# A change to a kernel

A Trainium2 kernel in raw Bass. Each change is traced through the code before it is run; then its result is given, and at the end why.

## The inputs

From the reference program:

~~~python
kernel_name = 'mk_xattn_ffn_d4_seqx_r8_9ecff3'
~~~

The reference program's inputs, by name, type and shape:

~~~text
x: float32 [16, 64, 128]
ctx_1024: float32 [16, 64, 128]
fside_1x16xSxS2_0: float32 [1, 16, 64, 64]
mask_BxS2_if0: int32 [16, 64]
mask_Bx1xSxS2_ik1: int32 [16, 1, 64, 64]
L0_xattn_Wq: float32 [128, 128]
L0_xattn_bq: float32 [128]
L0_xattn_Wk: float32 [128, 128]
L0_xattn_bk: float32 [128]
L0_xattn_Wv: float32 [128, 128]
L0_xattn_bv: float32 [128]
L0_xattn_Wo: float32 [128, 128]
L0_xattn_bo: float32 [128]
L0_ffn_gate_w: float32 [128, 8]
L0_ffn_gate_b: float32 [8]
L0_ffn_rw1: float32 [8, 128, 256]
L0_ffn_rb1: float32 [8, 256]
L0_ffn_rw2: float32 [8, 128, 256]
L0_ffn_rb2: float32 [8, 256]
L0_ffn_rw3: float32 [8, 256, 128]
L0_ffn_rb3: float32 [8, 128]
L0_ffn_sw1: float32 [2, 128, 256]
L0_ffn_sb1: float32 [2, 256]
L0_ffn_sw2: float32 [2, 128, 256]
L0_ffn_sb2: float32 [2, 256]
L0_ffn_sw3: float32 [2, 256, 128]
L0_ffn_sb3: float32 [2, 128]
L1_xattn_wqg: float32 [128]
L1_xattn_bqg: float32 [128]
L1_xattn_wkg: float32 [128]
L1_xattn_bkg: float32 [128]
L1_xattn_wvg: float32 [128]
L1_xattn_bvg: float32 [128]
L1_xattn_wql: float32 [128]
L1_xattn_bql: float32 [128]
L1_xattn_wkl: float32 [128]
L1_xattn_bkl: float32 [128]
L1_xattn_wvl: float32 [128]
L1_xattn_bvl: float32 [128]
L1_xattn_wp: float32 [128]
L1_xattn_bp: float32 [128]
L1_ffn_weight_q: int8 [128, 128]
L1_ffn_weight_scale: float32 [128]
L1_ffn_bias: float32 [128]
L2_xattn_Wk: float32 [128, 128]
L2_xattn_bk: float32 [128]
L2_xattn_Wv: float32 [128, 128]
L2_xattn_bv: float32 [128]
L2_xattn_Wq: float32 [128, 128]
L2_xattn_bq: float32 [128]
L2_xattn_Woff: float32 [80, 128]
L2_xattn_boff: float32 [80]
L2_xattn_Wo: float32 [128, 128]
L2_xattn_bo: float32 [128]
L2_ffn_scores: float32 [512, 8]
L2_ffn_expert_weights: float32 [512, 2]
L2_ffn_expert_indices: int32 [512, 2]
L2_ffn_w1: float32 [8, 128, 512]
L2_ffn_w2: float32 [8, 512, 128]
L2_ffn_bias: float32 [128]
L3_xattn_W_q: float32 [128, 128]
L3_xattn_b_q: float32 [128]
L3_xattn_W_k: float32 [128, 128]
L3_xattn_b_k: float32 [128]
L3_xattn_W_v: float32 [128, 128]
L3_xattn_b_v: float32 [128]
L3_xattn_W_o: float32 [128, 128]
L3_xattn_b_o: float32 [128]
L3_ffn_w_gate: float32 [384, 128]
L3_ffn_w_up: float32 [384, 128]
L3_ffn_w_down: float32 [128, 384]
~~~

## The kernel

This version passes the check below. Parts that the changes do not touch are left out, as marked.

~~~python
from contextlib import ExitStack
import numpy as np
import concourse.bass as bass
from concourse import mybir
P = 128
B, S, D = 16, 64, 128
T = B * S
NT = T // P
H, HD = 16, 8
NK = 5
NE, NSH, TOPK, FH = 8, 2, 2, 256
FF2, T2 = 512, 512
# ... lines 13 to 22 left out
AX = mybir.AxisListType
# ... lines 24 to 38 left out
C_IOTA = C_REF + S
C_ONES = C_IOTA + NE
C_END = C_ONES + 64
def shape_constants():
# ... lines 43 to 47 left out
    c[:, C_NEGM] = -(p % S)
    c[:, C_REF:C_REF + S] = ((p % S) % NK - 3)[:, None] + np.arange(S)[None, :]
    c[:, C_IOTA:C_IOTA + NE] = np.arange(NE)
    ones = c[:, C_ONES:C_ONES + 64].reshape(P, 2, 4, HD)
    for par in range(2):
        for h2 in range(2):
            ones[S * h2:S * h2 + S, par, 2 * par + h2] = 1.0
    c[:, C_ONES:C_ONES + 64] = ones.reshape(P, 64)
    return c
def row_picks():
    c = np.zeros((P, 26, P), np.float32)
    for b in range(2):
        for r in range(20):
            for part in range(3):
                c[S * b + 20 * part + r, r, S * b:S * b + S] = 1.0
                for g in range(2):
                    c[S * b + 20 * g + r, 20 + 3 * g + part, S * b + 20 * part + r] = 1.0
    return c.reshape(P, 26 * P)
def over(ap, axis, n):
    wide = ap.unsqueeze(axis)
    shape = list(wide.shape)
    shape[axis] = n
    return wide.broadcast_to(shape)
def build(nc, A, out):
    ctx = ExitStack()
    with ctx:
# ... lines 74 to 77 left out
        V, G, PE, AC = nc.vector, nc.gpsimd, nc.tensor, nc.scalar
# ... lines 79 to 82 left out
        woff = sb("woff", [P, 2, S])
# ... lines 84 to 91 left out
        kexp = sb("kexp", [P, B * 4 * S])
# ... lines 93 to 95 left out
        ps = ctx.enter_context(nc.psum_tensor("ps", [P, 8, 512], F32))
# ... lines 97 to 110 left out
        def dve_mark(ins):
            chained["dve"] += 1
            ins.then_inc(dve_chain, 1)
            return chained["dve"]
# ... lines 115 to 163 left out
        def layernorm(feature_major=True):
# ... lines 165 to 168 left out
            def _(dve):
# ... lines 170 to 182 left out
                for j in range(ON_DVE):
                    ins = V.tensor_scalar(h_tm[:, j, :], x_tm[:, j, :], mv[:, j, 0:1], rstd[:, j:j + 1],
                                          ALU.subtract, ALU.mult)
# ... lines 186 to 202 left out
            if feature_major:
                @block.tensor
                def _(pe):
                    if n == 0:
                        pe.wait_ge(const_in, 16)
                    for k in range(2):
# ... lines 209 to 212 left out
                        for j in range(4):
                            ins = PE.transpose(ps[:, 4 + k, 128 * j:128 * j + 128], h_tm[:, 4 * k + j, :], ident)
                        ins.then_inc(tr_ready, 1)
                n_fm[0] += 1
        def all_stats(tiles=range(NT)):
# ... lines 218 to 236 left out
        seen_scale = arena[:, 7168:7680].rearrange("p (j k) -> p j k", j=NT)
        seen_bias = l2buf[:].rearrange("p (j h k) -> p j h k", j=NT, h=H)
        def keys_values(n, layer, wk, wv, bq, bk, bv, masked, work, banks, ready, before_dve=None, keys=None):
# ... lines 240 to 256 left out
            def expand_keys(dve):
                dve.wait_ge(k_sb, 2)
                for k in range(2):
                    src = over(k_fm[:, 512 * k:512 * k + 512].rearrange("p (b k) -> p b k", b=8), 2, 4)
                    hm = over(over(const[:, C_HM:C_HM + 4], 2, S), 1, 8)
# ... lines 262 to 289 left out
            def _(pe):
# ... lines 291 to 296 left out
                for k in range(0 if keys else 2):
                    PE.matmul(ps[:, 6 + k, :], mat(wk), ctx_fm[:, 512 * k:512 * k + 512],
# ... lines 299 to 301 left out
                for g in range(4):
                    if g >= nb:
                        pe.wait_ge(v_sb, g - nb + 1)
                    for b in range(4):
                        for h2 in range(2):
                            ins = PE.matmul(ps[64 * h2:64 * h2 + 64, banks[g % nb], 128 * b:128 * b + 128],
                                            ctx_fm[:, (4 * g + b) * S:(4 * g + b + 1) * S], mat(wv),
                                            start=True, stop=True)
                    ins.then_inc(v_ps, 1)
            @block.scalar
            def _(act):
                ready(act)
                act.wait_ge(cols_in, 16)
                for k in range(0 if keys else 2):
                    act.wait_ge(k_ps, k + 1)
                    AC.activation(k_fm[:, 512 * k:512 * k + 512], ps[:, 6 + k, :], ACT.Identity,
                                  bias=col(bk)).then_inc(k_sb, 1)
            if before_dve is not None:
                before_dve()
            if not masked:
                block.scalar(spread_values)
            @block.vector
            def _(dve):
                ready(dve)
                dve.wait_ge(const_in, 16)
                dve.wait_ge(cols_in, 16)
                V.tensor_scalar(bqs[:, int(masked):int(masked) + 1], col(bq), 1.0 if masked else SCALE, None,
                                ALU.mult).then_inc(bq_ok, 1)
                if not masked:
                    expand_keys(dve)
                    for g in range(4):
                        evacuate(dve, g)
            if masked:
                return (kx_ready, vx_ready, bq_ok, guard), (evacuate, guard_keys, expand_keys, guard_values, spread_values, v_sb)
            return kx_ready, vx_ready, bq_ok, guard
        def attention(n, layer, wq, wo, bo, prepared, masked, bm_ready=None):
            kx_ready, vx_ready, bq_ok, guard = prepared
            s = lambda name: sem(f"{layer}_{name}")
            prob = [arena[:, 1024 * i:1024 * i + 1024] for i in range(3)]
            pT = [arena[:, 3072 + 1024 * i:4096 + 1024 * i] for i in range(2)]
            mx = arena[:, 6144:6144 + 32].rearrange("p (i h) -> p i h", i=2)
            rb = arena[:, 6208:6208 + 128]
            ones = const[:, C_ONES:C_ONES + 64].rearrange("p (t m) -> p t m", t=2)
            q_ps, q_sb = s("q_ps"), s("q_sb")
            q_ok, mx_ready, clean = (s("q_ok"), s("max"), s("clean")) if masked else (None, None, None)
            sc_ready, sc_read, sub_ready, exp_ready = s("scores"), s("scores_read"), s("less_max"), s("exp")
            ptT_ready, pt_ready = s("probsT"), s("probsT_sb")
            o_ready, rb_ready = s("o_ps"), s("sums")
            of_ready, y_ready, y_added = s("o_fm"), s("y"), s("y_added")
            @block.tensor
            def _(pe):
                if layer == "L3":
                    pe.wait_ge(x_done, n)
                for k in range(2):
                    wait_h_fm(pe, k if masked else 1)
                    PE.matmul(ps[:, 6 + k, :], mat(wq), h_fm[:, 512 * k:512 * k + 512],
                              start=True, stop=True).then_inc(q_ps, 1)
            @block.scalar
            def _(act):
                act.wait_ge(bq_ok, 1)
                for k in range(2):
                    act.wait_ge(q_ps, k + 1)
                    AC.activation(q_fm[:, 512 * k:512 * k + 512], ps[:, 6 + k, :], ACT.Identity,
                                  bias=bqs[:, int(masked):int(masked) + 1], scale=1.0 if masked else SCALE)\
                        .then_inc(q_sb, 1)
            @block.vector
            def _(dve):
                if masked:
                    for k in range(2):
                        dve.wait_ge(q_sb, k + 1)
                        guard(q_fm[:, 512 * k:512 * k + 512], 512, arena[:, 0:3072])
                        V.sem_inc(q_ok, 1)
                wait_h_tm(dve)
                dve.wait_ge(rows_in, 16)
                dve_link(V.tensor_tensor(x_tm[:], x_tm[:], over(row(bo), 1, NT), ALU.add))
            @block.tensor
            def _(pe):
                pe.wait_ge(q_ok if masked else q_sb, 1 if masked else 2)
                pe.wait_ge(kx_ready, 1)
                def scores(t):
# ... lines 382 to 391 stand in the diff
                        if g % 2 == 1:
                            ins.then_inc(sc_ready, 1)
                scores(0)
                for t in range(NT + 3):
                    if t + 1 < NT:
                        scores(t + 1)
                    if 0 <= t - 1 < NT:
                        j = t - 1
                        pe.wait_ge(clean if masked else exp_ready, j + 1)
                        for k in range(2):
                            if j >= 1:
                                pe.wait_ge(pt_ready, 2 * (j - 1) + k + 1)
                            for c in range(4):
                                ins = PE.transpose(ps[:, 4 + k, 128 * c:128 * c + 128],
                                                   prob[j % 3][:, (4 * k + c) * 128:(4 * k + c + 1) * 128], ident)
                            ins.then_inc(ptT_ready, 1)
                    if 0 <= t - 2 < NT:
                        j = t - 2
                        pe.wait_ge(pt_ready, 2 * j + 2)
                        if j == 0:
                            pe.wait_ge(vx_ready, 4)
                        else:
                            pe.wait_ge(of_ready, j)
                        for b in range(2):
                            for c in range(8):
                                g = c // 2
                                PE.matmul(ps[32 * g:32 * g + 32, 6, 64 * b:64 * b + 64], vx[:, 2 * j + b, c, :],
                                          pT[j % 2][:, 128 * c + 64 * b:128 * c + 64 * b + 64],
                                          start=(c % 2 == 0), stop=(c % 2 == 1))
                        for c in range(8):
                            ins = PE.matmul(ps[32 * (c // 2):32 * (c // 2) + 32, 6, 128:256], ones[:, c % 2, :],
                                            pT[j % 2][:, 128 * c:128 * c + 128], start=(c % 2 == 0), stop=(c % 2 == 1))
                        ins.then_inc(o_ready, 1)
                    if 0 <= t - 3 < NT:
                        j = t - 3
                        pe.wait_ge(of_ready, j + 1)
                        if j >= 1:
                            pe.wait_ge(y_added, j)
                        PE.matmul(ps[:, 7, 0:128], o_fm[:, j * P:j * P + P], mat(wo), start=True, stop=True)\
                            .then_inc(y_ready, 1)
            @block.scalar
            def _(act):
                for t in range(NT + 2):
                    if t < NT:
                        act.wait_ge(sub_ready, t + 1)
                        AC.activation(prob[t % 3], prob[t % 3], ACT.Exp).then_inc(exp_ready, 1)
                    if 0 <= t - 1 < NT:
                        j = t - 1
                        if j >= 2:
                            act.wait_ge(o_ready, j - 1)
                        for k in range(2):
                            act.wait_ge(ptT_ready, 2 * j + k + 1)
                            AC.activation(pT[j % 2][:, 512 * k:512 * k + 512], ps[:, 4 + k, :], ACT.Copy)\
                                .then_inc(pt_ready, 1)
            if masked:
                @block.gpsimd
                def _(pool):
                    for j in range(NT):
                        pool.wait_ge(mx_ready, j + 1)
                        pr3 = prob[j % 3].rearrange("p (h k) -> p h k", h=H)
                        G.tensor_tensor(pr3, pr3, over(mx[:, j % 2], 2, S), ALU.subtract).then_inc(sub_ready, 1)
            @block.vector
            def _(dve):
                if masked:
                    dve.wait_ge(bm_ready, NT)
                for t in range(NT + 5):
                    if t < NT:
                        pr = prob[t % 3].rearrange("p (g h k) -> p g h k", g=4, h=4)
# ... lines 460 to 466 stand in the diff
                                dve.wait_ge(sc_ready, 2 * t + g + 1)
                                V.tensor_tensor(pr[:, 2 * g:2 * g + 2], sc[g], over(over(seen_scale[:, t], 1, 4), 1, 2), ALU.mult)\
                                    .then_inc(sc_read, 1)
                            dve.wait_ge(sc_read, 2 * t + 2)
                            dve_link(V.tensor_tensor(pr3, pr3, seen_bias[:, t], ALU.add))
                            if t >= 2:
                                dve.wait_ge(sub_ready, t - 1)
                            V.tensor_reduce(mx[:, t % 2], pr3, AX.X, ALU.max).then_inc(mx_ready, 1)
                        else:
                            marks = []
                            for g in range(2):
                                dve.wait_ge(sc_ready, 2 * t + g + 1)
                                if g == 0 and t >= 1:
                                    dve.wait_ge(sc_read, 2 * t)
                                marks.append(dve_mark(V.tensor_reduce(mx4[:, 2 * g:2 * g + 2], sc[g], AX.X, ALU.max)))
                            for g in range(2):
                                dve.wait_ge(dve_chain, marks[g])
                                V.tensor_tensor(pr[:, 2 * g:2 * g + 2], sc[g], over(mx4[:, 2 * g:2 * g + 2], 3, S), ALU.subtract)\
                                    .then_inc(sc_read, 1)
                            dve.wait_ge(sc_read, 2 * t + 2)
                            V.sem_inc(sub_ready, 1)
                    if 0 <= t - 1 < NT and masked:
                        j = t - 1
                        dve.wait_ge(exp_ready, j + 1)
                        V.tensor_scalar(prob[j % 3], prob[j % 3], 0.0, None, ALU.max).then_inc(clean, 1)
                    if 0 <= t - 3 < NT:
                        j = t - 3
                        dve.wait_ge(o_ready, j + 1)
                        if masked:
                            dve_link(V.tensor_scalar(rb, ps[:, 6, 128:256], 1.0, None, ALU.max))
                            V.reciprocal(rb, rb).then_inc(rb_ready, 1)
                        else:
                            V.reciprocal(rb, ps[:, 6, 128:256]).then_inc(rb_ready, 1)
                        dve.wait_ge(rb_ready, j + 1)
                        V.tensor_tensor(o_fm[:, j * P:j * P + P], ps[:, 6, 0:128], rb, ALU.mult).then_inc(of_ready, 1)
                    if 0 <= t - 4 < NT:
                        j = t - 4
                        dve.wait_ge(y_ready, j + 1)
                        V.tensor_tensor(x_tm[:, j], x_tm[:, j], ps[:, 7, 0:128], ALU.add).then_inc(y_added, 1)
                    if 0 <= t - 5 < NT:
                        dve.wait_ge(y_added, t - 4)
                        ins = tile_stats(t - 5)
                dve_link(ins)
                V.sem_inc(x_done, 1)
        l0 = keys_values(0, "L0", "L0_xattn_Wk", "L0_xattn_Wv", "L0_xattn_bq", "L0_xattn_bk", "L0_xattn_bv",
                         False, arena[:, 0:5120], (0, 1, 2, 3), lambda eng: None, layernorm)
        attention(0, "L0", "L0_xattn_Wq", "L0_xattn_Wo", "L0_xattn_bo", l0, False)
        def moe0(n):
            s = lambda name: sem(f"moe0_{name}")
            lg_ps, lg_read, gates_ok, gT_ps, gT_ok = s("logits"), s("logits_read"), s("gates"), s("gatesT"), s("gatesT_sb")
            shifted, powered = s("less_max"), s("exp")
            by_ps, by_read = s("bias_ps"), s("bias_added")
            up_ps, silu_ok, glu_ok, y_ps, y_added = s("up_ps"), s("silu"), s("glu"), s("y_ps"), s("y_added")
            lin_ps = s("lin_ps")
            lg = arena[:, 0:64].rearrange("p (j e) -> p j e", j=NT)
            pr = arena[:, 64:128].rearrange("p (j e) -> p j e", j=NT)
            t1 = arena[:, 128:192].rearrange("p (j e) -> p j e", j=NT)
            t2 = arena[:, 192:256].rearrange("p (j e) -> p j e", j=NT)
            first = arena[:, 256:320].rearrange("p (j e) -> p j e", j=NT)
            m8 = arena[:, 320:328]
            back = arena[:, 328:336]
            gates = arena[:, 336:336 + NT * NQ].rearrange("p (j e) -> p j e", j=NT)
            gT = arena[0:NQ, 512:512 + T]
            silu = arena[:, 2048:2048 + 1024].rearrange("p (k t) -> p k t", k=2)
            glu = arena[:, 4096:4096 + 2048].rearrange("p (i k t) -> p i k t", i=2, k=2)
            units = [(e, half) for e in range(NQ) for half in range(2)]
            def bias_col(which, e, k):
                i = NC_EXP + which * 2 * NQ + 2 * e + k
                return cols[:, i:i + 1]
            @block.tensor
            def _(pe):
                pe.wait_ge(moe0_in, 96)
                wait_h_fm(pe)
                for j in range(NT):
                    ins = PE.matmul(ps[:, 6, NE * j:NE * j + NE], h_fm[:, j * P:j * P + P], gate_w[:],
                                    start=True, stop=True)
                ins.then_inc(lg_ps, 1)
            @block.scalar
            def _(act):
                act.wait_ge(shifted, 1)
                AC.activation(pr, t1, ACT.Exp).then_inc(powered, 1)
            def pick_first(src, dst):
                dve_link(V.tensor_reduce(m8, src, AX.X, ALU.max))
                dve_link(V.tensor_tensor(t2, src, over(m8, 2, NE), ALU.is_equal))
                dve_link(V.tensor_tensor(t2, t2, over(back, 1, NT), ALU.mult))
                dve_link(V.tensor_reduce(m8, t2, AX.X, ALU.max))
                dve_link(V.tensor_tensor(dst, t2, over(m8, 2, NE), ALU.is_equal))
            @block.vector
            def _(dve):
                V.tensor_scalar(back, const[:, C_IOTA:C_IOTA + NE], -1.0, float(NE), ALU.mult, ALU.add)
                V.memset(gates, 1.0 / NSH)
                dve.wait_ge(moe0_in, 96)
                dve.wait_ge(lg_ps, 1)
                dve_link(V.tensor_tensor(lg, ps[:, 6, 0:64].rearrange("p (j e) -> p j e", j=NT),
                                         over(gate_b[:], 1, NT), ALU.add))
                dve_link(V.tensor_reduce(m8, lg, AX.X, ALU.max))
                V.tensor_tensor(t1, lg, over(m8, 2, NE), ALU.subtract).then_inc(shifted, 1)
                dve.wait_ge(powered, 1)
                dve_link(V.tensor_reduce(m8, pr, AX.X, ALU.add))
                dve_link(V.reciprocal(m8, m8))
                dve_link(V.tensor_tensor(pr, pr, over(m8, 2, NE), ALU.mult))
                pick_first(pr, first)
                dve_link(V.scalar_tensor_tensor(out=t1, in0=first, scalar=-2.0, in1=pr, op0=ALU.mult, op1=ALU.add))
                dve_link(V.tensor_tensor(lg, first, pr, ALU.mult))
                pick_first(t1, first)
                dve_link(V.tensor_tensor(first, first, pr, ALU.mult))
                V.tensor_tensor(gates[:, :, 0:NE], lg, first, ALU.add).then_inc(gates_ok, 1)
            @block.tensor
            def _(pe):
                def up(u):
                    e, half = units[u]
                    t = slice(512 * half, 512 * half + 512)
                    for k in range(2):
                        if u >= 1:
                            pe.wait_ge(silu_ok, 2 * (u - 1) + k + 1)
                        PE.matmul(ps[:, k, :], w1[:, e, P * k:P * k + P], h_fm[:, t], start=True, stop=True)\
                            .then_inc(up_ps, 1)
                    for k in range(2):
                        if u >= 1:
                            pe.wait_ge(glu_ok, 2 * (u - 1) + k + 1)
                        PE.matmul(ps[:, 2 + k, :], w2[:, e, P * k:P * k + P], h_fm[:, t], start=True, stop=True)\
                            .then_inc(lin_ps, 1)
                def down(u):
# ... lines 590 to 593 left out
                    for t in range(4):
                        for k in range(2):
                            ins = PE.matmul(ps[:, 4 + u % 2, P * t:P * t + P], glu[:, u % 2, k, P * t:P * t + P],
# ... lines 597 to 600 left out
                for u in range(len(units)):
                    if u >= 1 and u + 1 < len(units):
                        up(u + 1)
                    if u == 1:
                        pe.wait_ge(gates_ok, 1)
                        for k in range(2):
                            for j in range(4):
                                ins = PE.transpose(ps[0:NQ, 6 + k, P * j:P * j + P], gates[:, 4 * k + j, :], ident)
                            ins.then_inc(gT_ps, 1)
                        pe.wait_ge(gT_ok, 2)
                        for k in range(2):
                            for j in range(4):
                                ins = PE.matmul(ps[:, 6 + k, P * j:P * j + P],
# ... lines 614 to 678 left out
        def input_scales(dve):
            dve.wait_ge(ffn3_in, 48)
            dve_link(V.tensor_reduce(wsc[:], blocks, AX.X, ALU.max, apply_absolute_value=True))
# ... lines 682 to 684 left out
            dve_link(V.tensor_reduce(sinv[:], mask_sb[:], AX.X, ALU.add))
            dve_link(V.tensor_scalar(sign[:], sinv[:], -1.0, float(S - 1), ALU.mult, ALU.add))
# ... lines 687 to 693 left out
        mask_sb = sb("mask_sb", [P, NT, S], I32)
# ... lines 695 to 700 left out
        def _(sp):
            sp.dma_start(l2buf[:, 0:26 * P], A["picks"]).then_inc(picks_in, 16)
            for b in range(2):
                sp.dma_start(mask_sb[S * b:S * b + S],
                             A["mask"].rearrange("(j b) s -> b j s", b=2)[b].partition_broadcast(S)).then_inc(mask_in, 16)
# ... lines 706 to 735 left out
        def keys_values_l2(pe, banks):
# ... lines 737 to 740 left out
            for bank in banks:
# ... lines 742 to 744 left out
                PE.matmul(at_ps.rearrange("p (j c) -> p j c", j=2), one, bkv, start=True, stop=False)
                for i in range(2):
                    j = 2 * bank + i
                    ins = PE.matmul(at_ps[:, 256 * i:256 * i + 256], ctx_fm[:, P * j:P * j + P], wkv,
                                    start=False, stop=(i == 1))
                ins.then_inc(kv_ps, 1)
        def keys_values_l2_blocks(act, banks):
            act.wait_ge(cleared, KV_CLEAR)
            for bank in banks:
                act.wait_ge(kv_ps, bank + 1)
                for b in range(2):
                    r = slice(S * b, S * b + S)
# ... lines 757 to 760 left out
        def channel_attention(n):
# ... lines 762 to 780 left out
            def _(pe):
                pe.wait_ge(wq_ok, 1)
                pe.wait_ge(x_done, n)
                for k, (bank, c0, c1) in enumerate(weight_banks):
                    if k == 2:
                        pe.wait_ge(wT_ok, 1)
                    for c in range(c0, c1):
                        ins = PE.transpose(ps[:, bank, P * (c - c0):P * (c - c0) + P], wn[:, c, :], ident)
                    ins.then_inc(wT_ps, 1)
                for i in range(sets):
                    pe.wait_ge(kg_ok, 2 * i + 2)
                    pe.wait_ge(q_ok, i + 1)
                    for b in range(B):
                        r = slice(S * (b % 2), S * (b % 2) + S)
                        for h in range(4):
                            c = slice(32 * h, 32 * h + 32)
                            ins = PE.matmul(ps[c, 2 * i + b % 2, 32 * (b // 2):32 * (b // 2) + 32], qa[r, i, b // 2, c], ka[r, i, b // 2, c],
# ... lines 798 to 803 left out
                for j in range(NT):
                    for half in range(2):
                        b = 2 * j + half
                        for i in range(sets):
                            ins = PE.matmul(ps[S * half:S * half + S, 4 + j // 4, P * (j % 4):P * (j % 4) + P],
                                            va[:, i, S * b:S * b + S], ab[:, B * i + NT * half + j, :],
# ... lines 810 to 813 left out
            def _(dve):
                for i in range(sets):
                    mi = slice(B * i, B * i + B)
                    dve.wait_ge(s_ps, i + 1)
                    sc = ps[:, 2 * i:2 * i + 2, 0:256].rearrange("p b (m e) -> p b m e", e=32)
                    pair = lambda v: v.rearrange("p (b m) -> p b m", b=2)
                    dve_link(V.tensor_reduce(pair(m32[:, mi]), sc, AX.X, ALU.max))
                    V.tensor_tensor(at[:, mi].rearrange("p (b m) e -> p b m e", b=2), sc,
                                    over(pair(m32[:, mi]), 3, 32), ALU.subtract).then_inc(sub_ok, 1)
                    dve.wait_ge(e_ok, i + 1)
                    dve_link(V.tensor_reduce(m32[:, mi], at[:, mi], AX.X, ALU.add))
# ... lines 825 to 859 left out
        def int8_linear(n):
# ... lines 861 to 874 left out
            def _(dve):
# ... lines 876 to 879 left out
                dve_link(V.tensor_reduce(am, h_tm[:], AX.X, ALU.max, apply_absolute_value=True))
# ... lines 881 to 896 left out
            def _(pe):
# ... lines 898 to 900 left out
                for j in range(NT):
                    ins = PE.transpose(tp[:, P * j:P * j + P], xq[:, j], ident_b[:])
                ins.then_inc(xT_ps, 1)
                pe.wait_ge(xT_ok, 1)
                for k in range(2):
                    for j in range(4):
                        i = 4 * k + j
                        ins = PE.matmul(ps[:, 2 + k, P * j:P * j + P], xT[:, P * i:P * i + P], wq8b[:],
                                        start=True, stop=True)
                    ins.then_inc(y_ps, 1)
                for k in range(2):
                    PE.matmul(ps[:, k, :], mat("L3_xattn_W_k"), ctx_fm[:, 512 * k:512 * k + 512],
# ... lines 913 to 920 left out
        def deformable(n):
# ... lines 922 to 937 left out
            sc = v4[:, 2752:2752 + 320].rearrange("p (i r b) -> p i r b", i=2, b=2)
# ... lines 939 to 951 left out
            def _(pe):
                for k in range(2):
                    wait_h_fm(pe, k)
                    PE.matmul(ps[:, 6 + k, :], mat("L2_xattn_Wq"), h_fm[:, 512 * k:512 * k + 512],
# ... lines 956 to 958 left out
                for g in range(2):
                    for b in range(2):
                        ins = PE.matmul(ps[S * b:S * b + S, 2 + g, :], woff[:, g, :], qv[:, :, b, :], start=True, stop=True)
                    ins.then_inc(off_ps, 1)
                pe.wait_ge(l3_keys[1], 2)
                for j in range(NT):
                    for b in range(2):
                        c = (j // 2) * 256 + P * b
                        ins = PE.matmul(ps[S * (j % 2):S * (j % 2) + S, c // 512, c % 512:c % 512 + P],
                                        h_fm[:, P * j + S * b:P * j + S * b + S], mat("L2_xattn_Wq"), start=True, stop=True)
# ... lines 969 to 971 left out
            def move(pe, k):
# ... lines 973 to 976 left out
                for i in range(3):
                    ins = PE.matmul(ps[:, 3, c], picks_b[:, 20 + 3 * (hg % 2) + i, :], parts[hg // 2][:, i, c],
# ... lines 979 to 999 left out
            def positions(eng, E, link, g, pairs, done):
                c = slice(S * pairs.start, S * pairs.stop)
                o, t = off[g][:, c], t1[g][:, c]
                def jq(v):
                    return v.rearrange("p (j q) -> p j q", q=S)
                eng.wait_ge(off_sb, g + 1)
                eng.wait_ge(scales_ok, 2)
                ref = over(const[:, C_REF:C_REF + S], 1, pairs.stop - pairs.start)
                sg, iv = over(sign[:, pairs], 2, S), over(sinv[:, pairs], 2, S)
# ... lines 1009 to 1012 left out
                link(E.tensor_tensor(o, o, t, ALU.subtract))
# ... lines 1014 to 1017 left out
                link(E.tensor_scalar(o, o, float(S) / (S - 1), -0.5, ALU.mult, ALU.add))
                link(E.tensor_copy(parts[g][:, 0, c], o))
                link(E.tensor_tensor(t, o, parts[g][:, 0, c], ALU.subtract))
                link(E.tensor_copy(parts[g][:, 1, c], t))
                E.tensor_tensor(parts[g][:, 2, c], t, parts[g][:, 1, c], ALU.subtract).then_inc(done, 1)
# ... lines 1023 to 1041 left out
            def _(pe):
                def broadcast(u, c):
# ... lines 1044 to 1047 left out
                    for i in range(2):
                        ins = PE.matmul(ps[:, m % 3, 256 * i:256 * i + 256], picks_b[:, 2 * c + i, :],
                                        ixm[:, hg, 256 * half:256 * half + 256], start=True, stop=True)
                    ins.then_inc(bc_ps, 1)
                def sample(w):
# ... lines 1053 to 1058 left out
                    for par in range(2):
                        j = 4 * half + 2 * i + par
                        for hl in range(4):
                            ins = PE.matmul(ps[32 * hl:32 * hl + 32, 4 + par, 0:NK * S], kvc[:, j, 4 * hg + hl, :],
                                            hats[:, u % 2, NK * hl:NK * hl + NK, S * (2 * i + par):S * (2 * i + par) + S],
                                            start=True, stop=True)
                    ins.then_inc(smp_ps, 1)
                def turn(w):
# ... lines 1067 to 1071 left out
                    for k in range(NK):
                        for h0, h1 in (((0, 2), (2, 4)) if k == 2 else ((0, 4),)):
                            at = 4 * k + h0
                            ins = PE.matmul(ps[:, 6 + at // 10, 32 * (at % 10):32 * (at % 10 + h1 - h0)], smp[:, w % 2, k, :],
# ... lines 1076 to 1099 left out
                for jp in range(4):
                    for b in range(2):
                        ins = PE.transpose(ps[:, jp // 2, 256 * (jp % 2) + P * b:256 * (jp % 2) + P * b + P],
# ... lines 1103 to 1105 left out
                for k in range(2):
                    pe.wait_ge(cT_ok, k + 1)
                    for i in range(4):
                        j = 4 * k + i
                        ins = PE.matmul(ps[:, 2 + k, P * i:P * i + P], o_fm[:, P * j:P * j + P], mat("L2_xattn_Wo"),
# ... lines 1111 to 1113 left out
            def _(act):
# ... lines 1115 to 1128 left out
                def exponentials(hg):
                    act.wait_ge(sc_ok, hg + 1)
                    AC.activation(sc[:, hg % 2], sc[:, hg % 2], ACT.Exp).then_inc(e_ok, 1)
                def to_sbuf(w):
# ... lines 1133 to 1135 left out
                    AC.activation(smp[:, w % 2, :, 0:S], ps[:, 4, 0:NK * S].rearrange("p (k q) -> p k q", k=NK), ACT.Copy)\
# ... lines 1137 to 1176 left out
            def _(dve):
# ... lines 1178 to 1181 left out
                def to_sbuf(w):
# ... lines 1183 to 1185 left out
                    V.tensor_copy(smp[:, w % 2, :, S:P], ps[:, 5, 0:NK * S].rearrange("p (k q) -> p k q", k=NK))\
                        .then_inc(smp_sb, 1)
                def multiply(w):
# ... lines 1189 to 1193 left out
                    pr = prod[:, w % 2]
                    V.tensor_tensor(pr.rearrange("p (k r) c -> p k r c", k=2), src,
                                    qx[:, hg % 2, 20 * jp:20 * jp + 20].rearrange("p (k r) c -> p k r c", k=2),
                                    ALU.mult).then_inc(prod_ok, 1)
                def add_up(w):
                    hg, jp, pr = w // 4, w % 4, prod[:, w % 2]
                    dve.wait_ge(prod_ok, w + 1)
                    dve_link(V.tensor_reduce(sc[:, hg % 2, 20 * jp:20 * jp + 20, :],
                                             pr.rearrange("p r (b d) -> p r b d", b=2), AX.X, ALU.add))
                def by_point(hg):
                    v = sc[:, hg % 2].rearrange("p (i k h) b -> p i (h b) k", i=4, k=NK)
                    return v, lambda t: t.rearrange("p (i c) -> p i c", i=4)
                def softmax(hg):
                    v, ic = by_point(hg)
                    dve_link(V.tensor_reduce(ic(mx), v, AX.X, ALU.max))
                    V.tensor_tensor(v, v, over(ic(mx), 3, NK), ALU.subtract).then_inc(sc_ok, 1)
                def context(hg):
                    v, ic = by_point(hg)
                    dve.wait_ge(e_ok, hg + 1)
                    dve_link(V.tensor_reduce(ic(rs), v, AX.X, ALU.add))
# ... lines 1214 to 1218 left out
                    dve_link(V.tensor_tensor(values, values, over(sc[:, hg % 2].rearrange("p r b -> p (r b)"), 2, HD), ALU.mult))
                    V.tensor_reduce(cxn[:, :, hg], sv[:, hg % 2].rearrange("p (i k h) c -> p i (h c) k", i=4, k=NK),
                                    AX.X, ALU.add).then_inc(c_ok, 1)
# ... lines 1222 to 1258 left out
        def moe2(n, beside_experts, beside_gelu):
# ... lines 1260 to 1299 left out
            def _(pe):
                wait_h_fm(pe)
                pe.wait_ge(moe2_in, 64)
                def up(e):
                    for k in range(4):
# ... lines 1305 to 1308 left out
                        PE.matmul(ps[:, k, :], m2w1[:, e, P * k:P * k + P], h_fm[:, 0:T2], start=True, stop=True)\
                            .then_inc(up_ps, 1)
                def down(e):
# ... lines 1312 to 1314 left out
                    for j in range(4):
                        for k in range(4):
                            ins = PE.matmul(ps[:, 4 + e % 2, P * j:P * j + P], hid[:, e % 2, k, P * j:P * j + P],
# ... lines 1318 to 1333 left out
        if LAST >= 6:
# ... lines 1335 to 1346 left out
            def _(sp):
                sp.wait_ge(x_done, 5)
                sp.dma_start(masks, A["attn_mask"].rearrange("(j p) k -> p j k", p=P)).then_inc(bias_in, 16)
                for b in range(2):
                    sp.dma_start(bias[S * b:S * b + S].rearrange("p (h k) -> p h k", h=H),
# ... lines 1352 to 1358 left out
            def beside_experts(dve, e):
# ... lines 1360 to 1368 left out
                if e == 3:
# ... lines 1370 to 1376 left out
                    V.tensor_scalar(seen_scale, seen, SCALE, None, ALU.mult)
# ... lines 1378 to 1398 left out
        def ffn3(n):
# ... lines 1400 to 1416 left out
            X, GT, UP, GS, OUT = range(5)
# ... lines 1418 to 1420 left out
            def all_max(dve, i):
                dve.wait_ge(all_ps, i + 1)
                dve_link(V.tensor_reduce(top, ps[:, 7, 0:P], AX.X, ALU.max))
# ... lines 1424 to 1429 left out
            def _(pe):
                def maximum(m):
                    pe.wait_ge(col_ok, m + 1)
                    PE.matmul(ps[:, 7, 0:P], amax.broadcast_to([P, P]), ident, start=True, stop=True).then_inc(all_ps, 1)
                maximum(X)
                pe.wait_ge(wT_ok, 3)
                for i, c0 in ((0, 0), (1, 3)):
                    for c in range(NCH):
                        for k in range(2):
# ... lines 1439 to 1443 left out
                            PE.matmul(ps[:, m % 4, :], wT[:, c0 + c, :], h_fm[:, 512 * k:512 * k + 512],
# ... lines 1445 to 1448 left out
                for k in range(2):
                    for j in range(4 * k, 4 * k + 4):
                        if j % 2 == 0:
                            pe.wait_ge(o_ok, min(j // 2 + 1, 3))
                        for c in range(NCH):
                            ins = PE.matmul(ps[:, k, P * (j % 4):P * (j % 4) + P],
# ... lines 1455 to 1478 left out
            def _(dve):
                V.memset(magic, MAGIC)
                V.memset(real[:, X:X + 1], 1.0 / 32767.0)
                wait_h_tm(dve)
                V.tensor_reduce(amax, h_tm[:].rearrange("p j d -> p (j d)"), AX.X, ALU.max, apply_absolute_value=True)\
                    .then_inc(col_ok, 1)
                all_max(dve, X)
                wait_h_fm(dve)
                marks = []
                for k in range(2):
                    v = h_fm[:, 512 * k:512 * k + 512]
                    marks.append(dve_mark(V.tensor_scalar(v, v, inv[:, X:X + 1], MAGIC, ALU.mult, ALU.add)))
                for k in range(2):
                    v = h_fm[:, 512 * k:512 * k + 512]
                    dve.wait_ge(dve_chain, marks[k])
                    V.tensor_scalar(v, v, -MAGIC, None, ALU.add).then_inc(x_ok, 1)
                for i in (GT, UP):
                    ins = V.tensor_scalar(real[:, i:i + 1], scl[:, X:X + 1], 1.0 / 32767.0, None, ALU.mult)
                dve_link(ins)
                def maxima(i):
                    for c in range(6):
                        dve.wait_ge(mm_sb, 6 * i + c + 1)
                        ins = V.tensor_reduce(cm[:, c:c + 1], (gate, up)[i][:, 512 * c:512 * c + 512], AX.X, ALU.max,
                                              apply_absolute_value=True)
                    dve_link(ins)
                    V.tensor_reduce(amax, cm[:, 0:6], AX.X, ALU.max).then_inc(col_ok, 1)
                maxima(0)
                all_max(dve, GT)
                mark = dve_mark(V.tensor_scalar(chunk(gate, 0), chunk(gate, 0), inv[:, GT:GT + 1], MAGIC, ALU.mult, ALU.add))
                for c in range(NCH):
                    after = mark
                    if c + 1 < NCH:
                        mark = dve_mark(V.tensor_scalar(chunk(gate, c + 1), chunk(gate, c + 1), inv[:, GT:GT + 1], MAGIC,
# ... lines 1512 to 1519 left out
                for c in range(NCH):
# ... lines 1521 to 1523 left out
                    ins = V.tensor_reduce(cm[:, c:c + 1], chunk(gate, c), AX.X, ALU.max, apply_absolute_value=True)
# ... lines 1525 to 1527 left out
                V.tensor_reduce(amax, cm[:, 0:NCH], AX.X, ALU.max).then_inc(col_ok, 1)
# ... lines 1529 to 1533 left out
                for c in range(NCH):
# ... lines 1535 to 1537 left out
                    ins = V.tensor_reduce(cm[:, c:c + 1], chunk(up, c), AX.X, ALU.max, apply_absolute_value=True)
# ... lines 1539 to 1541 left out
                V.tensor_reduce(amax, cm[:, 0:NCH], AX.X, ALU.max).then_inc(col_ok, 1)
# ... lines 1543 to 1572 left out
def kernel(**inputs):
# ... lines 1574 to 1584 left out
    woff = np.zeros((P, 2, S), np.float32)
    boff = np.zeros((2, S, 2), np.float32)
# ... lines 1587 to 1593 left out
    send = {
# ... lines 1595 to 1607 left out
        "attn_mask": a["mask_Bx1xSxS2_ik1"].reshape(T, S),
# ... lines 1609 to 1623 left out
    return r.results[0]["out_x"].reshape(B, S, D)
~~~

## The check

Each version is built for the chip and then run in the instruction-level simulator with its race detector on. The run must end, and the outputs must be finite and agree with the reference within bounds. A version can fail by a data race, a semaphore race, a deadlock, NaN or inf, wrong values, a read of memory that it has not written, or a refusal by the build. The simulator fills memory that was never written with NaN and refuses most reads of bytes that still belong to an earlier tile.

## Change 1, to the kernel above

~~~diff
--- before.py
+++ after.py
@@ -382,10 +382,10 @@
                     if masked and t == NT // 2:
                         pe.wait_ge(q_ok, 2)
                     for g in range(4):
-                        if t >= 1 and g % 2 == 0:
-                            pe.wait_ge(sc_read, 2 * (t - 1) + g // 2 + 1)
+                        if t >= 2 and g % 2 == 0:
+                            pe.wait_ge(sc_read, 2 * (t - 2) + g // 2 + 1)
                         for b in range(2):
-                            ins = PE.matmul(ps[64 * b:64 * b + 64, g, 0:256],
+                            ins = PE.matmul(ps[64 * b:64 * b + 64, 2 * (t % 2) + g // 2, 256 * (g % 2):256 * (g % 2) + 256],
                                             q_fm[32 * g:32 * g + 32, t * P + 64 * b:t * P + 64 * b + 64],
                                             kx[32 * g:32 * g + 32, 2 * t + b].rearrange("p h k -> p (h k)"),
                                             start=True, stop=True)
@@ -460,7 +460,7 @@
                         pr3 = prob[t % 3].rearrange("p (h k) -> p h k", h=H)
                         if t >= 3:
                             dve.wait_ge(ptT_ready, 2 * (t - 2))
-                        sc = [ps[:, 2 * g:2 * g + 2, 0:256].rearrange("p g (h k) -> p g h k", h=4) for g in range(2)]
+                        sc = [ps[:, 2 * (t % 2) + g].rearrange("p (g h k) -> p g h k", g=2, h=4) for g in range(2)]
                         mx4 = mx[:, 0].rearrange("p (g h) -> p g h", g=4)
                         if masked:
                             for g in range(2):
~~~

### Trace

1. Hunk by hunk.
   - Hunk 1, first part: the PE back-pressure in `scores(t)` changes from `t >= 1` with `sc_read` at least `2*(t-1) + g//2 + 1` to `t >= 2` with `2*(t-2) + g//2 + 1`.
   - Hunk 1, second part: the score matmul's output moves from bank `g`, columns 0:256, to bank `2*(t%2) + g//2`, columns `256*(g%2)` onward. Operands are unchanged.
   - Hunk 2: the DVE view `sc[g]` now covers the whole bank `2*(t%2) + g`, split as (2, 4, 64).

2. Bank arithmetic and shapes. At t=0, g=0,1 go to bank 0 and g=2,3 to bank 1. At t=1 they go to banks 2 and 3, at t=4 to banks 0 and 1, and at t=7 to banks 2 and 3. Columns are 0:256 for even g and 256:512 for odd g, so each output stays in one bank of 512 fp32. The DVE view of 512 columns becomes [128, 2, 4, 64], matching `pr[:, 2 * g:2 * g + 2]`. Head groups 2g and 2g+1 sit where the PE wrote them. The values are addressed correctly.

3. Does the looser wait let the PE overwrite unread scores? `scores(2)` with g=0 waits for `sc_read` >= 1, and with g=2 for >= 2. At t=2 the target is bank 0, then bank 1, last read by the DVE at t=0. The unmasked path reads each bank twice (max, then subtract), and `sc_read` increments on the subtract; the max precedes it through `dve.wait_ge(dve_chain, marks[g])`. The masked path reads each bank once, in the multiply that increments. At t=5 the waits are 7 and 8, covering t=3's two reads; at t=7 they are 11 and 12, covering t=5's. Every reuse of a bank is covered.

4. Can the first two trips hit an earlier user of banks 0 to 3? Previously `scores(0)` wrote all four after `pe.wait_ge(kx_ready, 1)`. Now t=0 writes banks 0 and 1, and t=1 writes banks 2 and 3 later on the same queue. Banks 2 and 3 are touched no sooner than before, so their earlier user gets at least the old margin; the increment of `kx_ready` is in left-out lines.

5. Deadlock? The DVE needs `sc_ready` >= 2t+g+1, raised after g=1 and after g=3. The PE's condition for a later t is weaker than before, and it still issues `scores(t+1)` before the transposes of t-1. No new cycle appears.

6. `start=True` on two matmuls of one bank: g=1 clears written-bits that g=0 set, but the data remain and every matmul is a complete group (`stop=True`). Nothing accumulates, so nothing is lost to the bits.

7. Which row tiles meet in a bank? The operands are `q_fm[32 * g:32 * g + 32, ...]` and `kx[32 * g:32 * g + 32, ...]`, with K=32 starting at partition 32g. So g=0 runs in row tile 0 and g=1 in row tile 32. Under the old output each g had its own bank, so no two row tiles shared one. Now at t=0 the sequence is:
   - g=0, b=0: row tile 0, partitions 0-63, bank 0, columns 0:256;
   - g=0, b=1: row tile 0, partitions 64-127, bank 0, columns 0:256;
   - g=1, b=0: row tile 32, partitions 0-63, bank 0, columns 256:512;
   - g=1, b=1: row tile 32, partitions 64-127, bank 0, columns 256:512.

8. Does anything order g=0 against g=1? The waits sit under `g % 2 == 0`, so none lies before g=1, and none at all exists at t=0. Does queue order suffice? The Trainium skill's "TensorE: Matmul & The Clock Gate" says matmuls in distinct row groups run concurrently, starting about 4 ns apart, though they finish in program order. Each matmul streams 256 columns, far longer than that start gap. Disjoint columns do not help.

9. Does b=1 between them separate the pair? The pair (g=0, b=1) and (g=1, b=0) are neighbours in the same bank but different quadrants. The pair (g=0, b=0) and (g=1, b=0) share quadrants 0 and 1, with one concurrently runnable matmul between them; (g=0, b=1) and (g=1, b=1) share quadrants 2 and 3. No semaphore lies between either pair. By contrast, `channel_attention` sends its two row halves `r` to different banks through `2 * i + b % 2`.

10. Weighing. The double buffering, indices and semaphore counts hold. The fault is the unordered writes of row tiles 0 and 32 into bank 0 (and 64 and 96 into bank 1) on the first trip of `scores`, recurring every trip. A detector that models PSUM banks should report it at the first layer's scores. The remaining doubt is whether the simulator tracks row tiles. The forecast is a PSUM bank conflict.

Verdict before the run: it fails with a data race (chance of passing: 22 in 100).

### Result

The version failed with a data race.

~~~text
PsumBankConflict: PSUM bank conflict (core 0): PE WRITE(ps) and the earlier PE WRITE(ps) both use PSUM bank 0, partitions 0-31, and nothing orders them: the earlier instruction is PE instruction #45 and engine PE is only synchronized with PE instructions through #44. PSUM collision: two Tensor Engine matmuls from different row tiles (stationary operands at SBUF partitions 0 and 32, tiling mode 32x64) write the same PSUM bank quadrant (partitions 0-63 and 0-63) without ordering. The PE array runs different row tiles of one tiling mode concurrently; on trn2 this is NRT error 1004 (PSUM_COLLISION) at 4 or more fp32 columns per matmul and silently wrong sums at 1-2 columns.
Prior Instruction I-238 :  PE Matmult wait:S[L0_kx]>=1 out=[dt.float32@ps_set:[[4096, 64], [1, 256]]] in=[dt.float32@kexp_set:[[4096, 32], [1, 256]], dt.float32@q_fm_set:[[1024, 32], [1, 64]]] start_tensor_calc=True stop_tensor_calc=True tile_size=(32, 64) tile_position=(0, 0) 
Current Instruction I-240 :  PE Matmult out=[dt.float32@ps_set+256:[[4096, 64], [1, 256]]] in=[dt.float32@kexp_set+131072:[[4096, 32], [1, 256]], dt.float32@q_fm_set+32768:[[1024, 32], [1, 64]]] start_tensor_calc=True stop_tensor_calc=True tile_size=(32, 64) tile_position=(32, 0) 
~~~

## Trying a fix

Steps 7 to 9 found it. I-238 is g=0, b=0 in row tile 0; I-240 is g=1, b=0 in row tile 32, at `ps_set+256`. Both write bank 0, partitions 0-63, and PE is synchronized only through #44, short of #45. Odd g must wait for even g.

~~~diff
--- before.py
+++ after.py
@@ -385,4 +385,6 @@
                         if t >= 2 and g % 2 == 0:
                             pe.wait_ge(sc_read, 2 * (t - 2) + g // 2 + 1)
+                        if g % 2 == 1:
+                            pe.wait_ge(sc_ready, 4 * t + g)
                         for b in range(2):
                             ins = PE.matmul(ps[64 * b:64 * b + 64, 2 * (t % 2) + g // 2, 256 * (g % 2):256 * (g % 2) + 256],
@@ -390,6 +392,5 @@
                                             kx[32 * g:32 * g + 32, 2 * t + b].rearrange("p h k -> p (h k)"),
                                             start=True, stop=True)
-                        if g % 2 == 1:
-                            ins.then_inc(sc_ready, 1)
+                        ins.then_inc(sc_ready, 1)
                 scores(0)
                 for t in range(NT + 3):
@@ -465,5 +466,5 @@
                         if masked:
                             for g in range(2):
-                                dve.wait_ge(sc_ready, 2 * t + g + 1)
+                                dve.wait_ge(sc_ready, 4 * t + 2 * g + 2)
                                 V.tensor_tensor(pr[:, 2 * g:2 * g + 2], sc[g], over(over(seen_scale[:, t], 1, 4), 1, 2), ALU.mult)\
                                     .then_inc(sc_read, 1)
@@ -476,5 +477,5 @@
                             marks = []
                             for g in range(2):
-                                dve.wait_ge(sc_ready, 2 * t + g + 1)
+                                dve.wait_ge(sc_ready, 4 * t + 2 * g + 2)
                                 if g == 0 and t >= 1:
                                     dve.wait_ge(sc_read, 2 * t)
~~~

Each g now raises `sc_ready`, so odd g waits for `4 * t + g`, the completion of the even g in its bank. The DVE waits for `4 * t + 2 * g + 2`, both groups of bank g. Reuse two trips later stays ordered through `sc_read`. The PE waits only for matmuls already issued, so no cycle arises, and no semaphore is added. The main risk is a hidden conflict with an earlier user of the banks; the counts themselves look sound. Chance of passing: 90 in 100.

The patched version passed the check.

The run confirms that the patch cures the fault; it was not run on a chip. Packing and double buffering stay. Given up is every overlap among the four groups of a trip except that of g=1 with g=2. The layout itself forbids only g=0 with g=1 and g=2 with g=3; the other pairs are kept apart because the waits stand in the one in-order PE queue. "Both groups of bank g" should name bank `2 * (t % 2) + g`. The printed lines show no other place to mend.

## Why change 1 failed

Rule, from the message and the PSUM skill page: TensorE writes from different row tiles of one tiling mode may not use one bank and quadrant at once, and software must order them.

In the first kernel the bank was `g`, so each row tile kept its own bank.

A chip would be harmed: the skill page measured error 1004 for such writes at four or more columns, and these have 256. This kernel on a chip is not run.

The trace in hindsight. Steps 7 and 8 decided it, and step 9 listed the reported pair. The result settles step 10's doubt: the simulator does track row tiles. Step 4 rested partly on left-out lines for the increment of `kx_ready`; the failure does not bear on that, and the patched version passed with that wait unchanged. The double buffering of step 3 is kept by the patched version with the same `sc_read` counts, `2 * (t - 2) + g // 2 + 1`.

To carry over. When a change packs several small-K matmul outputs into one PSUM bank, compare the start partitions of their operands: different row tiles of one tiling mode sharing a bank and quadrant need a completion wait or an explicit drain between them, even at disjoint columns.
